# A change to a kernel

A Trainium2 kernel in Tile for eight cores. Each change is traced through the code before it is run; then its result is given, and at the end why.

## The inputs

From the reference program:

~~~python
kernel_name = 'mk_flamingo_gated_d1_seqx_r4_356e8e'
~~~

The reference program's inputs, by name, type and shape, before any split over the cores:

~~~text
x: bfloat16 [8, 256, 512]
ctx_2048: bfloat16 [8, 256, 512]
g_xattn: bfloat16 [1]
g_ffn: bfloat16 [1]
L0_xattn_theta_w: bfloat16 [128, 256]
L0_xattn_theta_b: bfloat16 [128]
L0_xattn_phi_w: bfloat16 [128, 256]
L0_xattn_phi_b: bfloat16 [128]
L0_xattn_g_w: bfloat16 [128, 256]
L0_xattn_g_b: bfloat16 [128]
L0_xattn_ln_gamma: bfloat16 [128, 512]
L0_xattn_ln_beta: bfloat16 [128, 512]
L0_xattn_out_w: bfloat16 [256, 128]
L0_xattn_out_b: bfloat16 [256]
L0_ffn_Wg: bfloat16 [8, 512, 512]
L0_ffn_Wu: bfloat16 [8, 512, 512]
L0_ffn_Wd: bfloat16 [8, 512, 512]
L0_ffn_Wr: bfloat16 [512, 8]
L0_ffn_temperature: bfloat16 [1]
~~~

## The kernel

This version passes the check below.

~~~python
from concourse import mybir
import concourse.bass as bass
from concourse.kernels.custom_comms.operand import DstId, remote_transfer
from concourse.libnrt import (
    TRN2_NUM_CORES_PER_NODE as NODE,
    PhysicalAddress,
    get_dma_mask_from_physical,
    logical_to_physical_core_id,
)
from concourse.masks import make_identity
F32 = mybir.dt.float32
BF = mybir.dt.bfloat16
ALU = mybir.AluOpType
ACT = mybir.ActivationFunctionType
AX = mybir.AxisListType
ENG = mybir.EngineType
CORES = ("core_a", "core_b", "hbm")
LOWER = 0.21231792754821915
CENTER = 0.36787944117144233
def input_shard_spec():
    return {"x": (CORES, None, None), "ctx_2048": (CORES, None, None)}
def kernel(tc, ins, outs):
    nc = tc.nc
    out = outs[0]
    V, S, G, T = nc.vector, nc.scalar, nc.gpsimd, nc.tensor
    HALF = [slice(0, 256), slice(256, 512)]
    with (
        tc.tile_pool(name="cst", bufs=1) as cst,
        tc.tile_pool(name="wk", bufs=2) as wk,
        tc.tile_pool(name="sm", bufs=1) as sm,
        tc.tile_pool(name="ps", bufs=6, space=bass.MemoryType.PSUM) as pp,
        tc.tile_pool(name="psy", bufs=1, space=bass.MemoryType.PSUM) as py,
    ):
        def bank(shape, dt=F32, nm="bk"):
            return pp.tile(shape, dt, name=nm, tag="p")
        def const(shape, dt, nm):
            return cst.tile(shape, dt, name=nm)
        ms = tc.manual_schedule(engines={ENG.PE, ENG.Activation, ENG.DVE, ENG.SP, ENG.Pool})
        ms.__enter__()
        xt = const([128, 2, 512], BF, "xt")
        ct = const([128, 2, 512], BF, "ct")
        xr = ins["x"][0].rearrange("(c p) t -> p c t", p=128)
        cr = ins["ctx_2048"][0].rearrange("(c p) t -> p c t", p=128)
        thw = const([128, 256], BF, "thw")
        phw = const([128, 256], BF, "phw")
        gw = const([128, 256], BF, "gw")
        oww = const([128, 2, 128], BF, "oww")
        gam = const([128, 512], BF, "gam")
        bet = const([128, 512], BF, "bet")
        wr = const([128, 4, 8], BF, "wr")
        bias = const([128, 4], BF, "bias")
        gbrow = const([1, 128], BF, "gbrow")
        gsc = const([128, 3], BF, "gsc")
        S.preload_act_table_set("natural_log_exp_and_others")
        nc.sync.dma_start(out=xt[:, 0, :], in_=xr[:, 0, :])
        nc.scalar.dma_start(out=xt[:, 1, :], in_=xr[:, 1, :])
        nc.sync.dma_start(out=phw[:], in_=ins["L0_xattn_phi_w"][:, :])
        nc.scalar.dma_start(out=thw[:], in_=ins["L0_xattn_theta_w"][:, :])
        nc.sync.dma_start(out=ct[:], in_=cr)
        nc.scalar.dma_start(out=bias[:, 0:1], in_=ins["L0_xattn_theta_b"][:].unsqueeze(1))
        nc.scalar.dma_start(out=bias[:, 1:2], in_=ins["L0_xattn_phi_b"][:].unsqueeze(1))
        nc.sync.dma_start(out=gw[:], in_=ins["L0_xattn_g_w"][:, :])
        nc.sync.dma_start(out=gbrow[:], in_=ins["L0_xattn_g_b"][:].unsqueeze(0))
        nc.sync.dma_start(out=gsc[:, 0:1], in_=ins["g_xattn"][:].unsqueeze(0).to_broadcast([128, 1]))
        nc.sync.dma_start(out=oww[:], in_=ins["L0_xattn_out_w"][:, :].rearrange("(c p) l -> p c l", p=128))
        nc.sync.dma_start(out=bet[:], in_=ins["L0_xattn_ln_beta"][:, :])
        nc.sync.dma_start(out=gam[:], in_=ins["L0_xattn_ln_gamma"][:, :])
        nc.sync.dma_start(out=wr[:], in_=ins["L0_ffn_Wr"][:, :].rearrange("(k p) e -> p k e", p=128))
        onesb = const([128, 128], BF, "onesb")
        V.memset(onesb[:], 1.0)
        eps = const([128, 1], F32, "eps")
        V.memset(eps[:], 1e-5)
        ones = const([128, 128], F32, "ones")
        V.memset(ones[:], 1.0 / 65536.0)
        cen = const([128, 1], F32, "cen")
        V.memset(cen[:], 0.5 - CENTER)
        ident = const([128, 128], BF, "ident")
        make_identity(nc, ident[:])
        bf32 = const([128, 4], F32, "bf32")
        tg = const([128, 2], F32, "tg")
        te = const([128, 3], F32, "te")
        one = const([128, 1], F32, "one")
        V.memset(one[:], 1.0)
        G.dma_start(out=gsc[:, 1:2], in_=ins["g_ffn"][:].unsqueeze(0).to_broadcast([128, 1]))
        G.dma_start(out=gsc[:, 2:3], in_=ins["L0_ffn_temperature"][:].unsqueeze(0).to_broadcast([128, 1]))
        G.dma_start(out=bias[:, 2:4], in_=ins["L0_xattn_out_b"][:].rearrange("(c p) -> p c", p=128))
        G.tensor_copy(bf32[:, 0:2], bias[:, 0:2])
        W = {}
        for e in range(8):
            for k in ("Wg", "Wu", "Wd"):
                t = const([128, 4, 512], BF, f"{k}{e}")
                nc.sync.dma_start(out=t[:], in_=ins["L0_ffn_" + k][e].rearrange("(c p) f -> p c f", p=128))
                W[k, e] = t
        def warm(n):
            wp = bank([128, 4, 128])
            for _ in range(n):
                T.matmul(wp[:], lhsT=onesb[:], rhs=onesb[:].unsqueeze(1).to_broadcast([128, 4, 128]),
                         start=True, stop=True)
        def stat_tiles(nm):
            return [sm.tile([128, 2, w], F32, name=nm + k) for w, k in ((12, "s"), (2, "m"), (1, "l"), (1, "r"))]
        def rstd(L, c):
            S.activation(L[2][:, c, :], L[1][:, c, 1:2], ACT.Ln, bias=eps[:])
            S.activation(L[3][:, c, :], L[2][:, c, :], ACT.Exp, scale=-0.5)
        def wtrans(src):
            ps = bank([128, 2, 128], BF)
            for c in range(2):
                T.transpose(ps[:, c, :], src(c), ident[:])
            return ps
        xn = const([128, 2, 512], BF, "xn")
        thT, phT, gT, oT = (const([128, 2, 128], BF, n) for n in ("thT", "phT", "gT", "oT"))
        L1 = stat_tiles("l1")
        warm(6)
        ph_p = wtrans(lambda c: phw[:, c * 128:(c + 1) * 128])
        th_p = wtrans(lambda c: thw[:, c * 128:(c + 1) * 128])
        warm(2)
        for c in range(2):
            V.bn_stats(out=L1[0][:, c, 0:6], in_=xt[:, c, :])
            V.bn_aggr(out=L1[1][:, c, :], in_=L1[0][:, c, 0:6])
        rstd(L1, 0)
        S.copy(phT[:], ph_p[:])
        rstd(L1, 1)
        def norm_x(c):
            V.tensor_scalar(out=xn[:, c, :], in0=xt[:, c, :], scalar1=L1[1][:, c, 0:1], scalar2=L1[3][:, c, :],
                            op0=ALU.subtract, op1=ALU.mult)
        norm_x(0)
        V.tensor_copy(thT[:], th_p[:])
        norm_x(1)
        ph, th = (const([128, 512], BF, n) for n in ("ph", "th"))
        thp, php = ([bank([128, 256]) for _ in range(2)] for _ in range(2))
        def theta(q):
            for c in range(2):
                T.matmul(thp[q][:], lhsT=thT[:, c, :], rhs=ct[:, c, HALF[q]], start=(c == 0), stop=(c == 1))
        theta(0)
        for c in range(2):
            for q in range(2):
                T.matmul(php[q][:], lhsT=phT[:, c, :], rhs=xn[:, c, HALF[q]], start=(c == 0), stop=(c == 1))
        theta(1)
        g_p = wtrans(lambda c: gw[:, c * 128:(c + 1) * 128])
        for dst, src, b, q in ((th, thp, 0, 0), (ph, php, 1, 0), (ph, php, 1, 1), (th, thp, 0, 1)):
            if b == q:
                S.activation(dst[:, HALF[q]], src[q][:], ACT.Identity, bias=bf32[:, b:b + 1])
            else:
                V.tensor_scalar(out=dst[:, HALF[q]], in0=src[q][:], scalar1=bf32[:, b:b + 1], scalar2=None,
                                op0=ALU.add)
        S.copy(gT[:], g_p[:])
        nmb = sm.tile([128, 4], BF, name="nmb")
        sp, sc, pT, tx = ([None] * 4 for _ in range(4))
        rb = sm.tile([128, 4], F32, name="rb")
        tn = const([128, 4, 128], F32, "tn")
        tst = sm.tile([128, 4, 2], F32, name="tst")
        tsq = const([128, 4, 128], F32, "tsq")
        tsl = [slice(i * 128, (i + 1) * 128) for i in range(4)]
        def score(i):
            sp[i] = py.tile([128, 512], F32, name="y0") if i == 2 else bank([128, 512])
            T.matmul(sp[i][:], lhsT=th[:, tsl[i]], rhs=ph[:], start=True, stop=True)
        def rowmax(i):
            V.tensor_reduce(out=nmb[:, i:i + 1], in_=sp[i][:], axis=AX.X, op=ALU.max, negate=True)
        def scoreT(i):
            sc[i] = bank([128, 4, 128])
            for j in range(4):
                T.matmul(sc[i][:, j, :], lhsT=ph[:, tsl[j]], rhs=th[:, tsl[i]], start=(j == 0), stop=False)
        def shift(i):
            T.matmul(sc[i][:], lhsT=nmb[:, i:i + 1].to_broadcast([128, 128]),
                     rhs=ident[:].unsqueeze(1).to_broadcast([128, 4, 128]), start=False, stop=True)
        def expo(i):
            pT[i] = wk.tile([128, 4, 128], BF, name="pT", bufs=4)
            S.activation(pT[i][:], sc[i][:], ACT.Exp)
        def apply(i):
            tx[i] = bank([128, 130])
            for j in range(4):
                T.matmul(tx[i][:, 0:129], lhsT=pT[i][:, j, :], rhs=gs[:, j, 0:129], start=(j == 0), stop=(j == 3))
        def recip(i):
            V.reciprocal(rb[:, i:i + 1], tx[i][:, 128:129])
        def norm(i):
            if i != 2:
                V.tensor_scalar(out=tn[:, i, :], in0=tx[i][:, 0:128], scalar1=rb[:, i:i + 1], scalar2=0.0,
                                op0=ALU.mult, op1=ALU.add, accum_out=tst[:, i, 0:1])
            else:
                S.activation(tn[:, i, :], tx[i][:, 0:128], ACT.Copy, scale=rb[:, i:i + 1], accum_out=tst[:, i, 0:1])
        def square(i):
            if i == 3:
                S.activation(tsq[:, i, :], tx[i][:, 0:128], ACT.Square, scale=rb[:, i:i + 1],
                             accum_out=tst[:, i, 1:2])
            else:
                V.scalar_tensor_tensor(out=tsq[:, i, :], in0=tn[:, i, :], scalar=1.0, in1=tn[:, i, :], op0=ALU.mult,
                                       op1=ALU.mult, accum_out=tst[:, i, 1:2])
        R = lambda n, sh=[128, 2, 8]: sm.tile(sh, F32, name=n)
        hit = R("hit", [128, 1])
        gs = const([128, 4, 130], BF, "gs")
        V.memset(gs[:, :, 128:130], 1.0)
        gp = py.tile([128, 4, 128], F32, name="y1")
        T.matmul(gp[:], lhsT=onesb[0:1, :], rhs=gbrow[:].unsqueeze(1).to_broadcast([1, 4, 128]),
                 start=True, stop=True)
        def project(js):
            for j in js:
                for c in range(2):
                    T.matmul(gp[:, j, :], lhsT=xn[:, c, tsl[j]], rhs=gT[:, c, :], start=False, stop=(c == 1),
                             skip_group_check=True)
        def weigh(i):
            shift(i)
            expo(i)
        for i in range(2):
            score(i)
            rowmax(i)
        o_p = wtrans(lambda c: oww[:, c, :])
        S.activation(te[:, 0:1], gsc[:, 0:1], ACT.Exp, scale=2.0)
        S.activation(te[:, 1:2], te[:, 0:1], ACT.Ln, bias=one[:])
        S.copy(oT[:], o_p[:])
        S.activation(te[:, 2:3], te[:, 1:2], ACT.Exp, scale=-1.0)
        S.activation(tg[:, 0:1], te[:, 2:3], ACT.Identity, scale=-2.0, bias=one[:])
        scoreT(0)
        project(range(4))
        S.copy(gs[:, :, 0:128], gp[:])
        score(2)
        rowmax(2)
        weigh(0)
        scoreT(1)
        score(3)
        rowmax(3)
        weigh(1)
        scoreT(2)
        weigh(2)
        apply(0)
        scoreT(3)
        weigh(3)
        recip(0)
        norm(0)
        square(0)
        apply(1)
        apply(2)
        recip(1)
        norm(1)
        recip(2)
        square(1)
        norm(2)
        apply(3)
        recip(3)
        square(3)
        square(2)
        norm(3)
        V.tensor_scalar(out=hit[:], in0=gsc[:, 2:3], scalar1=2.0, scalar2=None, op0=ALU.mult)
        V.reciprocal(hit[:], hit[:])
        gb_p = [bank([128, 4, 128], BF) for _ in range(2)]
        for i, src in enumerate((gam, bet)):
            for j in range(4):
                T.transpose(gb_p[i][:, j, :], src[:, tsl[j]], ident[:])
        gamT = const([128, 4, 128], BF, "gamT")
        nbeT = const([128, 4, 128], BF, "nbeT")
        tgi = const([128, 2, 128], BF, "tgi")
        own = const([128, 2, 128], BF, "own")
        sc32 = const([128, 1, 128], F32, "sc32")
        G.tensor_scalar(out=sc32[:, 0, :], in0=ident[:], scalar1=tg[:, 0:1], scalar2=None, op0=ALU.mult)
        G.tensor_copy(tgi[:, 0, :], sc32[:, 0, :])
        G.tensor_tensor(out=tgi[:, 1, :], in0=sc32[:, 0, :], in1=tgi[:, 0, :], op=ALU.subtract)
        G.tensor_scalar(out=own[:], in0=oT[:], scalar1=tg[:, 0:1], scalar2=None, op0=ALU.mult)
        wrt = const([128, 3, 4, 8], BF, "wrt")
        wr32 = const([128, 4, 8], F32, "wr32")
        G.tensor_scalar(out=wrt[:, 0], in0=wr[:], scalar1=-1.0, scalar2=None, op0=ALU.mult)
        G.tensor_scalar(out=wr32[:], in0=wr[:], scalar1=tg[:, 0:1], scalar2=None, op0=ALU.mult)
        G.tensor_copy(wrt[:, 1], wr32[:])
        G.tensor_tensor(out=wrt[:, 2], in0=wr32[:], in1=wrt[:, 1], op=ALU.subtract)
        S.copy(gamT[:], gb_p[0][:])
        S.activation(nbeT[:], gb_p[1][:], ACT.Copy, scale=-1.0)
        y = [py.tile([128, 512], F32, name=f"y{c}") for c in range(2)]
        ysb = const([128, 2, 512], F32, "ysb")
        w32 = sm.tile([128, 2, 8], F32, name="w32")
        obias = const([128, 2], F32, "obias")
        G.tensor_scalar(out=obias[:], in0=bias[:, 2:4], scalar1=tg[:, 0:1], scalar2=None, op0=ALU.mult)
        def base(c, lo, hi):
            mms = [(ident[:], xt[:, c, :])]
            mms += [(tgi[:, 0, :], ct[:, c, :]), (own[:, c, :], bet[:]), (tgi[:, 1, :], ct[:, c, :])]
            for i in range(lo, hi):
                T.matmul(y[c][:], lhsT=mms[i][0], rhs=mms[i][1], start=(i == 0), stop=(i == 3))
        mm = sm.tile([128, 2], F32, name="mm")
        nv = sm.tile([128, 3], F32, name="nv")
        base(0, 0, 2)
        mep = bank([128, 4, 2])
        T.matmul(mep[:], lhsT=ones[:], rhs=tst[:], start=True, stop=True)
        base(0, 2, 4)
        base(1, 0, 4)
        V.tensor_reduce(out=mm[:], in_=mep[:].rearrange("p i k -> p k i"), axis=AX.X, op=ALU.add)
        V.scalar_tensor_tensor(out=nv[:, 0:1], in0=mm[:, 0:1], scalar=mm[:, 0:1], in1=mm[:, 1:2],
                               op0=ALU.mult, op1=ALU.subtract)
        S.activation(nv[:, 1:2], nv[:, 0:1], ACT.Ln, scale=-1.0, bias=eps[:])
        S.activation(nv[:, 2:3], nv[:, 1:2], ACT.Exp, scale=-0.5)
        w1 = const([128, 4, 128], F32, "w1")
        hn = const([128, 4, 128], BF, "hn")
        h = const([128, 512], BF, "h")
        V.scalar_tensor_tensor(out=w1[:], in0=tn[:], scalar=mm[:, 0:1], in1=gamT[:], op0=ALU.subtract, op1=ALU.mult)
        for q in range(2):
            js = slice(2 * q, 2 * q + 2)
            V.scalar_tensor_tensor(out=hn[:, js, :], in0=w1[:, js, :], scalar=nv[:, 2:3], in1=nbeT[:, js, :],
                                   op0=ALU.mult, op1=ALU.max)
        xcT = const([128, 2, 4, 256], BF, "xcT")
        xc_p = [bank([128, 4, 256], BF) for _ in range(2)]
        def turn(i, c):
            for k in range(4):
                T.transpose(xc_p[i][:, k, c * 128:(c + 1) * 128], (xt, ct)[i][:, c, tsl[k]], ident[:])
        for q in range(2):
            turn(0, q)
            hp = bank([128, 2, 128], BF)
            for j in range(2):
                T.transpose(hp[:, j, :], hn[:, 2 * q + j, :], ident[:])
            V.tensor_copy(h[:, HALF[q]], hp[:])
        S.copy(xcT[:, 0], xc_p[0][:])
        turn(1, 0)
        hw = bank([128, 8])
        for i, (src, w) in enumerate(((hn, wr), (nbeT, wrt[:, 0]))):
            for k in range(4):
                T.matmul(hw[:], lhsT=src[:, k, :], rhs=w[:, k, :], start=(i == 0 and k == 0), stop=(i == 1 and k == 3))
        hw2 = const([128, 2, 8], BF, "hw2")
        S.copy(hw2[:, 0, :], hw[:])
        V.tensor_tensor(out=hw2[:, 1, :], in0=hw[:], in1=hw2[:, 0, :], op=ALU.subtract)
        L2 = stat_tiles("l2")
        mv2, rs2 = L2[1], L2[3]
        for c in range(2):
            for q in range(2):
                T.matmul(y[c][:, HALF[q]], lhsT=own[:, c, :], rhs=h[:, HALF[q]], start=False, stop=True,
                         skip_group_check=True)
        turn(1, 1)
        S.copy(xcT[:, 1], xc_p[1][:])
        sw_p = bank([128, 8])
        for k in range(4):
            T.matmul(sw_p[:], lhsT=onesb[:], rhs=wr[:, k, :], start=(k == 0), stop=(k == 3))
        sw = sm.tile([128, 8], F32, name="sw")
        lp = bank([128, 2, 8])
        for c in range(2):
            mms = [(xcT[:, 0, k, c * 128:(c + 1) * 128], wr[:, k, :]) for k in range(4)]
            mms += [(own[:, c, :], hw2[:, p, :]) for p in range(2)]
            mms += [(xcT[:, 1, k, c * 128:(c + 1) * 128], wrt[:, p, k, :]) for k in range(4) for p in (1, 2)]
            for i, (a, b) in enumerate(mms):
                T.matmul(lp[:, c, :], lhsT=a, rhs=b, start=(i == 0), stop=(i == len(mms) - 1))
        warm(2)
        xb = const([128, 2, 512], BF, "xb")
        xT = const([128, 4, 256], BF, "xT")
        for c in range(2):
            V.bn_stats(out=L2[0][:, c, 0:6], in_=y[c][:])
            if c == 0:
                V.bn_aggr(out=mv2[:, c, :], in_=L2[0][:, c, 0:6])
                rstd(L2, c)
        def norm_y(c, sl=slice(0, 512)):
            V.tensor_scalar(out=xb[:, c, sl], in0=y[c][:, sl], scalar1=mv2[:, c, 0:1], scalar2=rs2[:, c, :],
                            op0=ALU.subtract, op1=ALU.mult)
        def transpose_x(src, c, dst, eng):
            xp = bank([128, 4, 128], BF)
            for k in range(4):
                T.transpose(xp[:, k, :], src[:, c, tsl[k]], ident[:])
            eng(dst[:, :, c * 128:(c + 1) * 128], xp[:])
        for k in range(4):
            norm_y(0, tsl[k])
            if k == 0:
                V.bn_aggr(out=mv2[:, 1, :], in_=L2[0][:, 1, 0:6])
                rstd(L2, 1)
        def quarter(k):
            xp = bank([128, 128], BF)
            T.transpose(xp[:], xb[:, 0, tsl[k]], ident[:])
            S.copy(xT[:, k, 0:128], xp[:])
        for k in range(3):
            quarter(k)
        norm_y(1)
        hts = {}
        pending = []
        def flush(keep=0):
            while len(pending) > keep:
                pending.pop(0)()
        def gate_up(e, t0, n, side=None):
            ts = slice(t0, t0 + n)
            nf = 512 // n
            hr = wk.tile([128, 4, n], BF, name=f"hr{n}", bufs=7 if n == 128 else 4)
            hts[e, t0] = hr
            for f2 in range(4 // nf):
                g = bank([128, nf, n])
                uu = bank([128, nf, n])
                for dst, w in ((g, W["Wg", e]), (uu, W["Wu", e])):
                    for q in range(nf):
                        f = f2 * nf + q
                        for k in range(4):
                            T.matmul(dst[:, q, :], lhsT=w[:, k, f * 128:(f + 1) * 128], rhs=xT[:, k, ts],
                                     start=(k == 0), stop=(k == 3))
                        if side is not None and dst is uu and q == nf // 2 - 1:
                            next(side, None)
                    flush()
                    if side is not None:
                        next(side, None)
                    flush()
                def evac(g=g, uu=uu, f2=f2):
                    sg = wk.tile([128, nf, n], BF, name=f"sg{n}", bufs=3)
                    S.activation(sg[:], g[:], ACT.Silu)
                    V.tensor_tensor(out=hr[:, f2 * nf:(f2 + 1) * nf, :], in0=sg[:], in1=uu[:], op=ALU.mult)
                pending.append(evac)
        def first_gate_up(side):
            hr = wk.tile([128, 4, 128], BF, name="hr128", bufs=7)
            hts[0, 0] = hr
            g, uu = bank([128, 4, 128]), bank([128, 4, 128])
            for k in range(4):
                if k == 1:
                    quarter(3)
                    S.preload_act_table_set("silu_and_others")
                if k == 3:
                    next(side, None)
                for dst, w in ((g, W["Wg", 0]), (uu, W["Wu", 0])):
                    for f in range(4):
                        T.matmul(dst[:, f, :], lhsT=w[:, k, tsl[f]], rhs=xT[:, k, 0:128], start=(f == 0 and k == 0),
                                 stop=(k == 3), skip_group_check=f > 0)
            def evac():
                sg = wk.tile([128, 4, 128], BF, name="sg128", bufs=3)
                S.activation(sg[:], g[:], ACT.Silu)
                V.tensor_tensor(out=hr[:], in0=sg[:], in1=uu[:], op=ALU.mult)
            pending.append(evac)
        def add_in(dp, e, c, sl, to=None):
            V.scalar_tensor_tensor(out=ysb[:, c, sl] if to is None else to, in0=dp, scalar=w32[:, c, e:e + 1],
                                   in1=ysb[:, c, sl], op0=ALU.mult, op1=ALU.add)
        def down(e, t0, n, to=None, alt=0, cs=None):
            ht = hts[e, t0]
            for c in cs or range(t0 // 128, (t0 + n) // 128):
                dp = py.tile([128, 512], F32, name=f"y{c ^ alt}")
                for f in range(4):
                    T.matmul(dp[:], lhsT=ht[:, f, c * 128 - t0:(c + 1) * 128 - t0], rhs=W["Wd", e][:, f, :],
                             start=(f == 0), stop=(f == 3))
                pending.append(lambda dp=dp, c=c: add_in(dp[:], e, c, slice(0, 512), to))
        def router():
            th2, z, z2, dist, wz, fm, wt, m8 = [R(n) for n in ("th2", "z", "z2", "dist", "wz", "fm", "wt", "m8")]
            ab = R("ab", [128, 2, 2, 8])
            s1, ne = R("s1", [128, 2]), R("ne", [128, 2])
            bc = lambda a: a[:].unsqueeze(2).to_broadcast([128, 2, 8])
            transpose_x(xb, 1, xT, V.tensor_copy)
            yield
            lg, rh = R("lg"), R("rh", [128, 2, 1])
            V.tensor_copy(sw[:], sw_p[:])
            V.tensor_scalar(out=rh[:], in0=rs2[:], scalar1=hit[:], scalar2=None, op0=ALU.mult)
            for c in range(2):
                V.scalar_tensor_tensor(out=lg[:, c, :], in0=sw[:], scalar=mv2[:, c, 0:1], in1=lp[:, c, :],
                                       op0=ALU.mult, op1=ALU.subtract, reverse1=True)
                S.activation(th2[:, c, :], lg[:, c, :], ACT.Tanh, scale=rh[:, c, :])
            yield
            S.activation(dist[:], th2[:], ACT.Abs, scale=0.5, bias=cen[:])
            S.activation(ab[:, 0], dist[:], ACT.Tanh, scale=5.0)
            S.activation(ab[:, 1], dist[:], ACT.Tanh, scale=0.5 / 0.3)
            S.activation(tg[:, 1:2], gsc[:, 1:2], ACT.Tanh)
            V.tensor_scalar(out=z[:], in0=th2[:], scalar1=2.0 * LOWER - 1.0, scalar2=None, op0=ALU.is_ge)
            V.scalar_tensor_tensor(out=z2[:], in0=th2[:], scalar=0.0, in1=z[:], op0=ALU.is_le, op1=ALU.mult)
            V.tensor_scalar(out=ab[:], in0=ab[:], scalar1=1.0, scalar2=None, op0=ALU.add)
            V.reciprocal(ab[:], ab[:])
            V.tensor_scalar(out=ab[:], in0=ab[:], scalar1=2.0, scalar2=-1.0, op0=ALU.mult, op1=ALU.add)
            yield
            for c in range(2):
                V.max(out=m8[:, c, :], in_=ab[:, 1, c, :])
            V.tensor_tensor(out=wz[:], in0=ab[:, 0], in1=z2[:], op=ALU.mult)
            V.memset(m8[:, :, 2:8], -1.0)
            V.tensor_reduce(out=s1[:], in_=wz[:], axis=AX.X, op=ALU.add)
            for c in range(2):
                V.match_replace(out=fm[:, c, :], in_to_replace=m8[:, c, :], in_values=ab[:, 1, c, :], imm_value=0.0)
            V.tensor_scalar(out=ne[:], in0=s1[:], scalar1=1e-8, scalar2=None, op0=ALU.is_lt)
            V.tensor_tensor(out=fm[:], in0=ab[:, 1], in1=fm[:], op=ALU.subtract)
            V.tensor_tensor(out=fm[:], in0=fm[:], in1=bc(ne), op=ALU.mult)
            yield
            V.tensor_tensor(out=wt[:], in0=fm[:], in1=wz[:], op=ALU.add)
            V.tensor_reduce(out=s1[:], in_=wt[:], axis=AX.X, op=ALU.add)
            V.tensor_scalar(out=s1[:], in0=s1[:], scalar1=1e-8, scalar2=None, op0=ALU.max)
            V.reciprocal(s1[:], s1[:])
            V.tensor_scalar(out=s1[:], in0=s1[:], scalar1=tg[:, 1:2], scalar2=None, op0=ALU.mult)
            V.tensor_tensor(out=w32[:], in0=wt[:], in1=bc(s1), op=ALU.mult)
            yield
            S.activation(ysb[:, 0, :], y[0][:], ACT.Identity, bias=obias[:, 0:1])
            yield
            S.activation(ysb[:, 1, :], y[1][:], ACT.Identity, bias=obias[:, 1:2])
        steps = [(0, 0, 128), (0, 128, 128)] + [(e, 0, 256) for e in range(1, 5)] + [(e, 0, 128) for e in (5, 6, 7)]
        fin = [(e, 128, 128) for e in (5, 6, 7)]
        AHEAD = 4
        PIECES = [(0, slice(0, 512)), (1, HALF[0]), (1, HALF[1])]
        ob = [const([128, p[1].stop - p[1].start], BF, f"ob{i}") for i, p in enumerate(PIECES)]
        every = [[const([128, 4, p[1].stop - p[1].start], BF, f"every{i}{k}") for k in range(2)]
                 for i, p in enumerate(PIECES)]
        r = router()
        first_gate_up(r)
        for s in steps[1:AHEAD]:
            gate_up(*s, side=r)
        for _ in r:
            pass
        main = len(steps) - AHEAD
        for i, s in enumerate(steps[:main]):
            down(*s)
            gate_up(*steps[i + AHEAD])
        down(*steps[main], cs=[0])
        gate_up(*fin[0])
        for i, s in enumerate(steps[main + 1:]):
            down(*s, alt=(i + 1) % 2, to=ob[0][:] if i == 2 else None)
            flush(1)
        gate_up(*fin[1])
        gate_up(*fin[2])
        def down_half(i, q):
            e = 4 + i
            ht = hts[4, 0][:, :, 128:256] if i == 0 else hts[e, 128]
            dp = bank([128, 256])
            for f in range(4):
                T.matmul(dp[:], lhsT=ht[:, f, :], rhs=W["Wd", e][:, f, HALF[q]], start=(f == 0), stop=(f == 3))
            pending.append(lambda: add_in(dp[:], e, 1, HALF[q], ob[1 + q][:] if i == 3 else None))
        for k, iq in enumerate(((0, 0), (1, 0), (0, 1), (2, 0), (3, 0), (1, 1), (2, 1), (3, 1))):
            down_half(*iq)
            flush(k == 0)
        ms.__exit__(None, None, None)
        with tc.collective(replica_groups=[list(range(8))], shared_outs=[t[:] for p in every for t in p], sems=6) as cc:
            for arm in tc.SwitchCoreId([ENG.Pool], n=256):
                rank = arm.logical % 8
                phys = lambda r: logical_to_physical_core_id(
                    (arm.logical - rank + r) % NODE, arm.node_id_4 & 1, trn_type="TRN2")
                dst = phys(0)
                pa = PhysicalAddress.from_phys(dst)
                mask = lambda r: get_dma_mask_from_physical(phys(r), dst)
                if rank == 0:
                    cc.wait_entry_barrier(synchronizes=[every[0][0][:]])
                for i in range(3):
                    if rank:
                        cc.remote_dma_fused([remote_transfer(
                            dst_ids=[DstId(rid=pa.rid, pnc=pa.pnc)], dma_engine_mask=mask(rank),
                            remote_sem=cc.sems[2 * i + rank // 4].sem, src=ob[i][:],
                            dst=every[i][rank // 4][:, rank % 4, :])])
                    else:
                        for k in range(2):
                            cc.wait_inc(cc.sems[2 * i + k],
                                        sum(bin(mask(r)).count("1") for r in range(max(1, 4 * k), 4 * k + 4)),
                                        acquire=[every[i][k][:]])
        pid = nc.sync.partition_id()
        with tc.If(pid == 0):
            for i, (c, sl) in enumerate(PIECES):
                rows = out[:, c * 128:(c + 1) * 128, sl].rearrange("r p t -> p r t")
                nc.sync.dma_start(out=rows[:, 0, :], in_=ob[i][:])
                nc.sync.dma_start(out=rows[:, 1:4, :], in_=every[i][0][:, 1:4, :])
                nc.sync.dma_start(out=rows[:, 4:8, :], in_=every[i][1][:])
~~~

## The check

Each version is built for the chip and then run in the instruction-level simulator with its race detector on. The run must end, and the outputs must be finite and agree with the reference within bounds. A version can fail by a data race, a semaphore race, a deadlock, NaN or inf, wrong values, a read of memory that it has not written, or a refusal by the build. The simulator fills memory that was never written with NaN and refuses most reads of bytes that still belong to an earlier tile. Tile gives a tile its slot at its first write; tiles of one tag take their slots in the order in which the code first writes them, while other ready work may be reordered; a deadlock over slots is found when the kernel is built.

## Change 1, to the kernel above

~~~diff
--- before.py
+++ after.py
@@ -271,12 +271,21 @@
             mms += [(tgi[:, 0, :], ct[:, c, :]), (own[:, c, :], bet[:]), (tgi[:, 1, :], ct[:, c, :])]
             for i in range(lo, hi):
                 T.matmul(y[c][:], lhsT=mms[i][0], rhs=mms[i][1], start=(i == 0), stop=(i == 3))
+        xcT = const([128, 2, 4, 256], BF, "xcT")
+        xc_p = [bank([128, 4, 256], BF)] + [None] * 2
+        def turn(i, c):
+            for k in range(4):
+                dst = xc_p[1 + c][:, k, :] if i else xc_p[0][:, k, c * 128:(c + 1) * 128]
+                T.transpose(dst, (xt, ct)[i][:, c, tsl[k]], ident[:])
         mm = sm.tile([128, 2], F32, name="mm")
         nv = sm.tile([128, 3], F32, name="nv")
         base(0, 0, 2)
         mep = bank([128, 4, 2])
         T.matmul(mep[:], lhsT=ones[:], rhs=tst[:], start=True, stop=True)
         base(0, 2, 4)
+        turn(0, 0)
+        turn(0, 1)
+        S.copy(xcT[:, 0], xc_p[0][:])
         base(1, 0, 4)
         V.tensor_reduce(out=mm[:], in_=mep[:].rearrange("p i k -> p k i"), axis=AX.X, op=ALU.add)
         V.scalar_tensor_tensor(out=nv[:, 0:1], in0=mm[:, 0:1], scalar=mm[:, 0:1], in1=mm[:, 1:2],
@@ -291,38 +300,36 @@
             js = slice(2 * q, 2 * q + 2)
             V.scalar_tensor_tensor(out=hn[:, js, :], in0=w1[:, js, :], scalar=nv[:, 2:3], in1=nbeT[:, js, :],
                                    op0=ALU.mult, op1=ALU.max)
-        xcT = const([128, 2, 4, 256], BF, "xcT")
-        xc_p = [bank([128, 4, 256], BF) for _ in range(2)]
-        def turn(i, c):
-            for k in range(4):
-                T.transpose(xc_p[i][:, k, c * 128:(c + 1) * 128], (xt, ct)[i][:, c, tsl[k]], ident[:])
+        hw = bank([128, 8])
+        hw2 = const([128, 2, 8], BF, "hw2")
+        def through(src, w, ks, start=False, stop=False):
+            for k in ks:
+                T.matmul(hw[:], lhsT=src[:, k, :], rhs=w[:, k, :], start=start and k == ks[0], stop=stop and k == ks[-1])
         for q in range(2):
-            turn(0, q)
             hp = bank([128, 2, 128], BF)
             for j in range(2):
                 T.transpose(hp[:, j, :], hn[:, 2 * q + j, :], ident[:])
             V.tensor_copy(h[:, HALF[q]], hp[:])
-        S.copy(xcT[:, 0], xc_p[0][:])
-        turn(1, 0)
-        hw = bank([128, 8])
-        for i, (src, w) in enumerate(((hn, wr), (nbeT, wrt[:, 0]))):
-            for k in range(4):
-                T.matmul(hw[:], lhsT=src[:, k, :], rhs=w[:, k, :], start=(i == 0 and k == 0), stop=(i == 1 and k == 3))
-        hw2 = const([128, 2, 8], BF, "hw2")
-        S.copy(hw2[:, 0, :], hw[:])
-        V.tensor_tensor(out=hw2[:, 1, :], in0=hw[:], in1=hw2[:, 0, :], op=ALU.subtract)
+            if q == 0:
+                through(nbeT, wrt[:, 0], range(4), start=True)
+        through(hn, wr, range(4), stop=True)
         L2 = stat_tiles("l2")
         mv2, rs2 = L2[1], L2[3]
+        def ctx_part(c):
+            xc_p[1 + c] = bank([128, 4, 128], BF)
+            turn(1, c)
+            S.copy(xcT[:, 1, :, c * 128:(c + 1) * 128], xc_p[1 + c][:])
+        ctx_part(0)
         for c in range(2):
             for q in range(2):
                 T.matmul(y[c][:, HALF[q]], lhsT=own[:, c, :], rhs=h[:, HALF[q]], start=False, stop=True,
                          skip_group_check=True)
-        turn(1, 1)
-        S.copy(xcT[:, 1], xc_p[1][:])
+        ctx_part(1)
         sw_p = bank([128, 8])
         for k in range(4):
             T.matmul(sw_p[:], lhsT=onesb[:], rhs=wr[:, k, :], start=(k == 0), stop=(k == 3))
         sw = sm.tile([128, 8], F32, name="sw")
+        warm(3)
         lp = bank([128, 2, 8])
         for c in range(2):
             mms = [(xcT[:, 0, k, c * 128:(c + 1) * 128], wr[:, k, :]) for k in range(4)]
@@ -330,13 +337,14 @@
             mms += [(xcT[:, 1, k, c * 128:(c + 1) * 128], wrt[:, p, k, :]) for k in range(4) for p in (1, 2)]
             for i, (a, b) in enumerate(mms):
                 T.matmul(lp[:, c, :], lhsT=a, rhs=b, start=(i == 0), stop=(i == len(mms) - 1))
-        warm(2)
         xb = const([128, 2, 512], BF, "xb")
         xT = const([128, 4, 256], BF, "xT")
         for c in range(2):
             V.bn_stats(out=L2[0][:, c, 0:6], in_=y[c][:])
             if c == 0:
+                V.tensor_copy(hw2[:, 0, :], hw[:])
                 V.bn_aggr(out=mv2[:, c, :], in_=L2[0][:, c, 0:6])
+                V.tensor_tensor(out=hw2[:, 1, :], in0=hw[:], in1=hw2[:, 0, :], op=ALU.subtract)
                 rstd(L2, c)
         def norm_y(c, sl=slice(0, 512)):
             V.tensor_scalar(out=xb[:, c, sl], in0=y[c][:, sl], scalar1=mv2[:, c, 0:1], scalar2=rs2[:, c, :],
@@ -396,7 +404,7 @@
                 if k == 1:
                     quarter(3)
                     S.preload_act_table_set("silu_and_others")
-                if k == 3:
+                if k == 2:
                     next(side, None)
                 for dst, w in ((g, W["Wg", 0]), (uu, W["Wu", 0])):
                     for f in range(4):
~~~

### Trace

1. The hunks in order.
 - Hunk 1: `xcT`, `xc_p` and `turn` move up. `xc_p` becomes one full bank plus two later entries. `turn(0, 0)`, `turn(0, 1)` and `S.copy(xcT[:, 0], ...)` now sit between `base(0, 2, 4)` and `base(1, 0, 4)`. Tag "p" is touched.
 - Hunk 2: `hw` and `hw2` are declared before the `hn` transposes. `through` issues the `nbeT` half of `hw` first and the `hn` half last. The two writes of `hw2` disappear from this place. `ctx_part(c)` takes a half bank for each c and copies each half into `xcT[:, 1]`. `warm(3)` goes before `lp`.
 - Hunk 3: `warm(2)` goes. The two writes of `hw2` reappear inside the `bn_stats` loop, on the Vector engine, under `if c == 0`.
 - Hunk 4: the first `next(side, None)` in `first_gate_up` moves from k == 3 to k == 2.

2. Hunk 1, `turn` for i = 0. With c = 0, the destinations are `xc_p[0][:, k, 0:128]` for k = 0..3; with c = 1 they are `xc_p[0][:, k, 128:256]`. Together they cover [128, 4, 256] of bf16, which is 2048 bytes, one PSUM bank. The sources are `xt[:, c, tsl[k]]` and `ident`, both written near the top of the kernel. `S.copy(xcT[:, 0], xc_p[0][:])` follows both calls, so every byte that it reads is written. Each run is 128 unit-step bf16 elements on an even start, which matches the Trainium skill's PSUM page on 2-byte transposes landing at their own addresses.

3. Does placing these transposes between `base(0, ...)` and `base(1, ...)` disturb an accumulation? `base(0, 2, 4)` has closed y0's group with `stop=(i == 3)`, and `base(1, ...)` starts its own group in y1. `xc_p[0]` is a tag "p" bank, distinct from y0 and y1, so the bits that a transpose clears belong to another bank. Nothing breaks here.

4. Hunk 2, the `hw` group. At q = 0, after the `hp` transposes, `through(nbeT, wrt[:, 0], range(4), start=True)` issues k = 0 with start true and k = 1, 2, 3 with start false. After the q loop, `through(hn, wr, range(4), stop=True)` adds k = 0..3, with stop at k = 3. The total is eight matmuls, one start and one stop, as before in another order. `nbeT` comes from `S.activation(nbeT[:], ...)` and `wrt[:, 0]` from a GpSimd `tensor_scalar`, both earlier. Between the two halves the PE writes a different bank, `hp` for q = 1. The sum is intact.

5. `ctx_part`. For c = 0, `xc_p[1] = bank([128, 4, 128], BF)` is made, then `turn(1, 0)` writes `xc_p[1][:, k, :]` for k = 0..3. For c = 1 the same happens with `xc_p[2]`. The list has three entries, so index 2 exists. The copies fill `xcT[:, 1, :, 0:128]` and `xcT[:, 1, :, 128:256]`, which is all that the `lp` loop reads of `xcT[:, 1]`. Both are traced ahead of that loop.

6. Who writes `hw2` before `lp` reads it? The `lp` loop still has `mms += [(own[:, c, :], hw2[:, p, :]) for p in range(2)]`. For c = 0 the list has 4 + 2 + 8 = 14 entries, and entries 4 and 5 are `hw2[:, 0, :]` and `hw2[:, 1, :]`, the moving operands of `T.matmul(lp[:, 0, :], ...)`. For c = 1 the same two are read again.
 The old text had `S.copy(hw2[:, 0, :], hw[:])` and a `V.tensor_tensor` into `hw2[:, 1, :]` well above this loop. Both lines are removed. The new writers are `V.tensor_copy(hw2[:, 0, :], hw[:])` and `V.tensor_tensor(out=hw2[:, 1, :], ...)`, and they stand below the loop, after `xb` and `xT` are declared.

7. Could a dependency still put the write ahead of the read? Dependencies are collected per instruction as the code is traced. When entry 4 is traced, `hw2` has only `hw2 = const([128, 2, 8], BF, "hw2")` behind it, and that call writes nothing. So the matmul has no producer to wait for on `hw2`. When the Vector writes are traced later, the earlier reads in `lp` are accesses that the writes must follow, a write-after-read edge in the wrong direction for the data.
 Is the `lp` loop deferred in a function, so that it runs after the stats loop? No: it is plain code at kernel level, neither in `router()` nor in a `pending` closure. No other line writes `hw2`.

8. What do the reads find? `hw2` is in the `cst` pool with bufs=1 and a name of its own, so no earlier `hw2` tile supplies valid values. The tile receives its slot at its first write, and that write comes after the read. Either the read refers to a tile with no written bytes, or it is rejected as such. Had it gone through, NaN would enter `lp`, then `lg`, `th2` and the routing weights. The unwritten read is the earlier event.

9. Is there a slot cycle before that point? First writes of tag "p" from here run: `gb_p[0]`, `gb_p[1]`, `mep`, `xc_p[0]`, `hp`, `hw`, `hp`, `xc_p[1]`, `xc_p[2]`, `sw_p`, the `warm(3)` bank, `lp`. The long-lived ones are `hw`, released by the Vector writes of `hw2`; `sw_p`, released in the router; and `lp`. Three of six slots are held, and the rest turn over after at most one reader. `hw` is not needed by anything between it and its readers, whose other inputs are already issued, so three slots suffice and no cycle appears.

10. Operands of the moved writes. `V.tensor_copy(hw2[:, 0, :], hw[:])` reads PSUM and writes SBUF. The subtraction takes one PSUM input, `hw`, and one SBUF input, `hw2[:, 0, :]`, within the Vector engine's limit of one PSUM tensor input. They are legal, only late.

11. Hunk 4. At k == 2 the router's first step runs `transpose_x(xb, 1, xT, V.tensor_copy)`, filling `xT[:, :, 128:256]`; `norm_y(1)` has already written `xb[:, 1]`. `first_gate_up` reads only `xT[:, k, 0:128]`, and `quarter(3)` at k == 1 still precedes the k == 3 read. The banks held are `sw_p`, `lp`, `g` and `uu`, leaving two for the transposes. This move is sound.

12. Weighing: the slot count, the accumulation order and the router move hold up. The one fault is certain on every schedule: the `lp` matmuls read `hw2[:, 0, :]` and `hw2[:, 1, :]` before any instruction has written them, since both writers now follow in the code. The expected first failure is a read of never-written memory. NaN downstream, or a builder complaint about a tile without a slot, would be another face of the same fault.

Verdict before the run: it reads memory that it has not written, or goes out of bounds (chance of passing: 3 in 100).

### Result

The version read memory that it had not written, or went out of bounds.

~~~text
concourse.bass_interp.WorkerFailure: Worker process crashed during simulation: 1 (exit code 1), 2 (exit code 1), 3 (exit code 1), 4 (exit code 1), 5 (exit code 1), 6 (exit code 1), 7 (exit code 1), 8 (exit code 1)
Worker 1 raised RuntimeError: Attempt to read data for sbuf tensor hw2_439 (id: 89) accessed memory that's uninitialized
(The other workers' errors are in this exception's `raised`, and on stderr.)
~~~

## Trying a fix

Steps 6 to 8 found this fault. `hw2_439` is the `hw2` constant, whose slices 0 and 1 are entries 4 and 5 of `mms` in the `lp` loop; change 1 left both Vector writers below that loop, so all eight workers fail alike. The stats loop must precede `lp`.

~~~diff
--- before.py
+++ after.py
@@ -330,4 +330,11 @@
             T.matmul(sw_p[:], lhsT=onesb[:], rhs=wr[:, k, :], start=(k == 0), stop=(k == 3))
         sw = sm.tile([128, 8], F32, name="sw")
+        for c in range(2):
+            V.bn_stats(out=L2[0][:, c, 0:6], in_=y[c][:])
+            if c == 0:
+                V.tensor_copy(hw2[:, 0, :], hw[:])
+                V.bn_aggr(out=mv2[:, c, :], in_=L2[0][:, c, 0:6])
+                V.tensor_tensor(out=hw2[:, 1, :], in0=hw[:], in1=hw2[:, 0, :], op=ALU.subtract)
+                rstd(L2, c)
         warm(3)
         lp = bank([128, 2, 8])
@@ -340,11 +347,4 @@
         xb = const([128, 2, 512], BF, "xb")
         xT = const([128, 4, 256], BF, "xT")
-        for c in range(2):
-            V.bn_stats(out=L2[0][:, c, 0:6], in_=y[c][:])
-            if c == 0:
-                V.tensor_copy(hw2[:, 0, :], hw[:])
-                V.bn_aggr(out=mv2[:, c, :], in_=L2[0][:, c, 0:6])
-                V.tensor_tensor(out=hw2[:, 1, :], in0=hw[:], in1=hw2[:, 0, :], op=ALU.subtract)
-                rstd(L2, c)
         def norm_y(c, sl=slice(0, 512)):
             V.tensor_scalar(out=xb[:, c, sl], in0=y[c][:, sl], scalar1=mv2[:, c, 0:1], scalar2=rs2[:, c, :],
~~~

Both writes of `hw2` now come before the `lp` matmuls in the code, so the matmuls wait for them. The moved loop needs only `y`, `hw` and `L2`, all ready above it, and the order on each engine stays the same. It also places the last reads of `hw` ahead of the first write of `lp`, which eases the six slots. The remaining risk is a second fault hidden behind the first, such as slots in the router section. Chance of passing: 91 in 100.

The patched version passed the check.

The run confirms that with both `hw2` writers above the `lp` loop the check passes, though the patched version was not run on a chip. The patch cures the fault; from entry 4 on, `lp` no longer overlaps the first `bn_stats`. "all eight workers fail alike": the unwritten read is printed for Worker 1 alone. "The stats loop must precede `lp`": only the two writes must. "needs only `y`, `hw` and `L2`": `rstd` also reads `eps`.

## Why change 1 failed

The rule comes from the order of the code and from the message: a tile must be written before the line that reads it, since Tile orders a read only behind writes already traced. Before the change, `S.copy(hw2[:, 0, :], hw[:])` and the subtraction stood above the `lp` loop and gave its matmuls their producers.

By the failing order a chip would multiply whatever those bytes hold into the router's logits. That is not run.

The trace in hindsight. Steps 6 and 7 decided it, and both hold. The result settles the alternative left open in steps 8 and 12: the build raised nothing, and the simulator stopped at the read. The patched version keeps the early `turn(0, 0)` and `turn(0, 1)`, the split `hw` group, the half-bank `ctx_part` and the move to `k == 2`. Its pass agrees with steps 2 to 5, 10 and 11 in simulation, but no run tested one of these hunks alone. Step 9's account of when `hw` is released was for the failing order; in the patched one the bank order is still `sw_p`, the `warm(3)` bank, `lp`, but the last reads of `hw` now precede all but `sw_p` of these three in the code.

To carry over. When a change moves the instructions that fill a tile to a later place, find every line that reads the tile and check that each still stands after the new writers of the bytes that it reads, since Tile orders a read only behind writes already in the code.
